# A change to a kernel

A Trainium2 kernel in Tile. Each change is traced through the code before it is run; then its result is given, and at the end why.

## The kernel

This version passes the check below. Parts that the changes do not touch are left out, as marked.

~~~python
import math
from collections import deque
from contextlib import ExitStack, contextmanager
from itertools import chain, cycle, islice, repeat
from types import SimpleNamespace
import concourse.bass as bass
import concourse.tile as tile
from concourse import mybir
from concourse.bass import ts
from concourse.masks import make_identity
from concourse._compat import with_exitstack
F32 = mybir.dt.float32
# ... lines 13 to 18 left out
P = 128
B, L, D = 64, 64, 256
NT = B * L
CH = 512
NCH = NT // CH
KD = D // P
# ... lines 25 to 28 left out
def setup(ctx, tc, a):
    nc = tc.nc
    g = SimpleNamespace(nc=nc, tc=tc, a=a)
    const = ctx.enter_context(tc.tile_pool(name="const", bufs=1))
    g.ident = const.tile([P, P], F32, name="ident")
    make_identity(nc, g.ident)
# ... lines 35 to 58 left out
    before = g.psum
# ... lines 60 to 103 left out
def conditioned_scan(g, keep, loads, between):
# ... lines 105 to 108 left out
    with tc.tile_pool(name="cv", bufs=1) as cvp:
# ... lines 110 to 131 left out
        with tc.tile_pool(name="scan", bufs=1) as sp, tc.tile_pool(name="conv", bufs=2) as cp2:
# ... lines 133 to 142 left out
            for c in range(NCH // 2):
                chunks = (c, c + NCH // 2)
                convs = []
                for h in range(2):
                    conv = cp2.tile([P, KD, CB, L], F32, name=f"conv{h}")
                    for q in range(2):
                        ps = bank(g, (P, 4, KD, L), tag="acc")
                        for j in range(4):
                            nc.tensor.transpose(ps[:, j], cv[:, chunks[h] * CB + q * 4 + j, :], g.ident)
# ... lines 152 to 157 left out
                got = []
                for i, (lhs, rhs) in enumerate(((w.Wp[:, :, 0:N], convs), (w.Wp[:, :, N : 2 * N], convs), (w.Ws, xs))):
# ... lines 160 to 168 left out
                    got.append(t)
                sB, sC, sU = got
# ... lines 171 to 177 left out
def attention_loads(g, pool, raw):
# ... lines 179 to 181 left out
    HK, HV = w.H * w.K, w.H * w.V
# ... lines 183 to 191 left out
    w.Wout = pool.tile([P, HV // P, D], F32, name="Wout")
    return w
def attention_weights(g, pool, raw, w):
    nc, a = g.nc, g.a
    HK, HV = w.H * w.K, w.H * w.V
# ... lines 197 to 201 left out
    W, Wo, bo = w.raw, w.Wo, w.bo
    ps = bank(g)
    for k in range(KD):
        nc.tensor.transpose(ps[:, ts(k, P)], w.Wo2[:, ts(k, P)], g.ident)
    nc.scalar.copy(Wo.rearrange("p k n -> p (k n)"), ps[:, :D])
    ps = bank(g)
    for k in range(KD):
        nc.tensor.matmul(ps, Wo[:, k, :], W[:, k, : 2 * HK], start=(k == 0), stop=(k == KD - 1))
    evict(nc, 0, w.Wqkv, ps)
    ps = bank(g, (P, HV // P, L))
    for i in range(HV // P):
        for k in range(KD):
            nc.tensor.matmul(ps[:, i, :], W[:, k, 2 * HK + i * P : 2 * HK + (i + 1) * P], Wo[:, k, :L], start=(k == 0), stop=(k == KD - 1))
    evict(nc, 1, w.Wv, ps)
    ps = bank(g)
    for i in range(W.shape[2] // P):
        for k in range(KD):
            nc.tensor.matmul(ps[:, i : i + 1], W[:, k, ts(i, P)], bo[:, k : k + 1], start=(k == 0), stop=(k == KD - 1))
    nc.vector.tensor_copy(w.b, ps[:, : W.shape[2] // P])
    some = raw.tile([P, KD + 1], F32, name="some")
    nc.vector.tensor_scalar(some[:, :KD], bo, 0.0, None, ALU.not_equal)
    nc.vector.tensor_reduce(some[:, KD:], some[:, :KD], AX.X, ALU.add)
    ps = bank(g)
# ... lines 225 to 242 left out
def value_weights(g, w, v, out, scale=1.0):
    nc = g.nc
    for i in range(0, w.H // 2, 2):
        ps = bank(g, (P, 2, D), tag="acc")
        for j in range(2):
            for r in range(2):
                rows = slice(r * L, (r + 1) * L)
                nc.tensor.matmul(ps[rows, j, :], v(i + j, rows), w.Wout[rows, i + j, :], start=True, stop=True)
        nc.vector.tensor_scalar(out[:, i : i + 2, :], ps, scale, None, ALU.mult)
def attention(g, wa, cs, beside, close_banks, spare, c, ones):
# ... lines 253 to 257 left out
    rows = spare[:, n : 2 * n].rearrange("p (u i n) -> p u i n", i=2, n=P)
# ... lines 259 to 263 left out
    for i in range(NT // CH // 2):
        ps = bank(g, (P, 2, 2, P), tag="acc")
        for j in range(4):
            nc.tensor.transpose(ps[:, j // 2, j % 2], cs2[:, ts(i * 4 + j, P)], g.ident)
        evict(nc, 1, rows[:, ts(i, 2)], ps)
    close_banks()
    (some,) = nc.values_load_multi_w_load_instructions(wa.any, min_val=0, max_val=D)[1]
    with tc.If(some > 0), pairs_of_banks(g):
        c = c.rearrange("p (i d) -> p i d", d=D)
        bv = lambda i, r: wa.bv[r, i : i + 1].to_broadcast([L, L])
        made = iter((lambda: value_weights(g, wa, bv, c, 1.0 / L),))
        attend(g, wa, cs2, units, lambda u, i: ones, c, made, ())
# ... lines 276 to 280 left out
def unit(pool, i, q=None):
    v = SimpleNamespace()
    v.q = pool.tile([P, 2, 2, CB // 2, 4, L], F32, name=f"q{i}") if q is None else q
    v.k = pool.tile([P, 2, 2, CH // 2], F32, name=f"k{i}")
    return v
def project(g, wa, cs2, u, v, part):
    nc = g.nc
    UT = CH // 2
    HK = wa.H * wa.K
# ... lines 290 to 292 left out
    ps = [bank(g, (P, 2, UT)) for _ in range(2)]
    for hg in groups:
        for h in range(2):
            W = wa.Wqkv[half(h), i * HK + hg * P : i * HK + (hg + 1) * P]
            nc.tensor.matmul(ps[h][:, hg, :], W, cs2[half(h), ts(u, UT)], start=True, stop=True)
# ... lines 298 to 310 left out
def attend(g, wa, cs2, units, keys, M, beside, last):
    nc, tc = g.nc, g.tc
    H = wa.H
    HK = H * wa.K
# ... lines 315 to 319 left out
    with (
        tc.tile_pool(name="at2", bufs=2) as p2,
        tc.tile_pool(name="at3", bufs=3) as p3,
    ):
        def scores(v, h, i):
# ... lines 325 to 334 left out
            for r in range(2):
                m = mx.rearrange("p (hg r i) -> p r hg i", r=2, i=4)[:, r]
                nc.vector.tensor_reduce(m, ps[r], AX.X, ALU.max)
                nc.vector.tensor_tensor(
                    E.rearrange("p (hg r i) n -> p r hg i n", r=2, i=4)[:, r],
                    ps[r],
                    m.unsqueeze(3).to_broadcast([P, 2, 4, L]),
# ... lines 342 to 347 left out
            nc.gpsimd.tensor_mul(E, E, z.unsqueeze(2).to_broadcast([P, H, L]))
# ... lines 349 to 413 left out
def ternary(g, pool, w, ones, name, wq):
# ... lines 415 to 418 left out
    def pieces():
# ... lines 420 to 430 left out
    return wq, s[:, 0:1], pieces()
# ... lines 432 to 438 left out
    w.w2q, w.m2, two = ternary(g, pool, w.w2, ones, "w2", room[:, n:])
# ... lines 440 to 450 left out
        ps = bank(g)
# ... lines 452 to 457 left out
def ffn0(g, w, steps, loads):
# ... lines 459 to 466 left out
    with (
        tc.tile_pool(name="f1", bufs=1) as p1,
        tc.tile_pool(name="f2", bufs=2) as p2,
        tc.tile_pool(name="f3", bufs=3) as p3,
    ):
        w1q, m1, w2q, m2, ys, d = w.w1q, w.m1, w.w2q, w.m2, w.ys, w.d
        sums, roots = {}, {}
        def square_sums(x, n, at, **kw):
            for t in range(T):
                junk = p1.tile([P, n], BF16, name=f"junk{n}")
                nc.scalar.activation(junk, x[:, t, :], AF.Square, accum_out=sums[at[0]][:, at[1], t : t + 1], **kw)
# ... lines 478 to 498 left out
        def weighted(x, add, wn, n):
            st = p3.tile([P, 3, T], F32, name=f"st{n}")
            am, sc, back = (st[:, i, :] for i in range(3))
            wide = wn.unsqueeze(1).to_broadcast([P, T, n])
            if add is None:
# ... lines 504 to 525 left out
        def product(p, v, turn_):
            xs = p2.tile([P, KD, PT, B], F32, name="xs")
            nc.gpsimd.tensor_tensor(
                xs, xt[:, :, ts(p, PT), :], ys.unsqueeze(2).to_broadcast([P, KD, PT, B]), ALU.mult
# ... lines 530 to 536 left out
            nc.vector.tensor_tensor(gm, ps, d.unsqueeze(1).to_broadcast([P, T, D]), ALU.mult)
# ... lines 538 to 573 left out
        def down(p, v, turn_):
            po = bank(g, (P, KD, TP), tag="acc")
            for t in range(T):
# ... lines 577 to 581 left out
                for k in range(KD):
                    nc.tensor.transpose(po[:, k, ts(t, P)], o[:, ts(k, P)], g.ident)
# ... lines 584 to 588 left out
        for turn_ in range(NP + depth):
# ... lines 590 to 595 left out
            for i, (stage, late) in enumerate(stages):
                if i % 2 == 0:
                    next(more, None)
# ... lines 599 to 629 left out
def rnn(g, w, hs):
# ... lines 631 to 633 left out
    order = lambda ins: g.tc.stamp_issue_order_token(ins.ins, "recurrence")
    def ahead(t0, ps):
        for o in range(KD):
            ins = nc.tensor.matmul(
# ... lines 638 to 644 left out
            order(ins)
            for k in range(KD):
                ins = nc.tensor.matmul(
# ... lines 648 to 654 left out
                order(ins)
    for t0 in range(0, L, TB):
        now = g.steps.tile([P, KD, TB, B], F32, name="steps")
        ahead(t0, now)
        for t in range(t0, t0 + TB):
            for k in range(KD):
                prev = hs[:, k, :, t - 1] if t else g.condT[:, k, :]
                for o in range(KD):
                    ins = nc.tensor.matmul(
                        now[:, o, t - t0, :],
                        w.Wh[:, k, ts(o, P)],
                        prev,
                        start=False,
                        stop=(k == KD - 1),
                        skip_group_check=True,
                    )
                    order(ins)
            nc.scalar.activation(hs[:, :, :, t], now[:, :, t - t0, :], AF.Tanh)
            yield
def mamba_weights(g, pool):
    nc, a = g.nc, g.a
    w = SimpleNamespace()
    w.I = a["m_xproj"].shape[0]
    w.S = a["m_A_log"].shape[1]
    w.R = a["m_W_dt"].shape[0]
    w.NI = w.I // P
    w.Win = pool.tile([P, KD, 2 * w.I], F32, name="Win")
    nc.sync.dma_start(w.Win, a["m_W_in"].rearrange("(k p) n -> p k n", p=P))
    w.Wxp = pool.tile([P, w.NI, w.R + 2 * w.S], F32, name="Wxp")
    nc.sync.dma_start(w.Wxp, a["m_xproj"].rearrange("(k p) n -> p k n", p=P))
    w.Wdt = pool.tile([w.R, w.I], F32, name="Wdt")
    nc.sync.dma_start(w.Wdt, a["m_W_dt"])
    w.Wout = pool.tile([P, w.NI, D], F32, name="mWout")
    nc.sync.dma_start(w.Wout, a["m_W_out"].rearrange("(k p) n -> p k n", p=P))
    w.taps = pool.tile([P, w.NI, 4], F32, name="taps")
    nc.sync.dma_start(w.taps, a["m_conv_w"].rearrange("(k p) n -> p k n", p=P))
    w.col = pool.tile([P, 3, w.NI], F32, name="mcol")
    for i, n in enumerate(("m_conv_b", "m_b_dt", "m_D")):
        nc.sync.dma_start(w.col[:, i, :], a[n].rearrange("(k p) -> p k", p=P))
    w.A = pool.tile([P, w.NI, w.S], F32, name="A")
    nc.sync.dma_start(w.A, a["m_A_log"].rearrange("(k p) n -> p k n", p=P))
    return w
MID, END = "mid", "end"
def mamba(g, w, hs, beside):
    nc, tc = g.nc, g.tc
    NI, S, R = w.NI, w.S, w.R
    W = R + 2 * S
    C0 = R + S
    assert C0 % 32 == 0 and S <= 32
    NB = 2
    PI = 2
    STEPS = NI // PI * S
    LEFT = 40
    BESIDE = 56
    BESIDE_LAST = 72
    hs2 = hs.rearrange("p k b t -> p k (b t)")
    seq = lambda t: t.rearrange("p (b l) -> p b l", l=L)
    with (
        tc.tile_pool(name="m1", bufs=1) as p1,
        tc.tile_pool(name="m2", bufs=2) as p2,
        tc.tile_pool(name="m3", bufs=3) as p3,
        tc.tile_pool(name="m5", bufs=5) as p5,
        tc.tile_pool(name="mps", bufs=1, space=PSUM) as pp,
    ):
        A = p1.tile([P, NI, S], F32, name="negA")
        nc.scalar.activation(A, w.A, AF.Exp)
        nc.vector.tensor_scalar(A, A, -1.0, None, ALU.mult)
        tags = cycle(("mp", "yp0", "yp1", "cb"))
        one = lambda: pp.tile([P, CH], F32, tag=next(tags), name="mp")
        g.psum, g.tag = pp, "mq"
        dAs = [pp.tile([P, CB, L], F32, name=f"dA{i}") for i in range(3)]
        for t in dAs:
            nc.vector.memset(t[:, :, 0:1], 0.0)
        rows = 2 * 32 + S
        parts = [p1.tile([rows, CH], BF16, name=f"parts{i}") for i in range(2)]
        for t in parts:
            nc.gpsimd.memset(t, 0.0)
        unit = p1.tile([P, 2], F32, name="unit")
        for i in range(2):
            nc.gpsimd.memset(unit[:, i : i + 1], 1.0 - 2.0 * i)
        pick = p1.tile([rows, S], BF16, name="pick")
        nc.gpsimd.memset(pick, 0.0)
        for i in range(3):
            r = slice(i * 32, i * 32 + S)
            nc.vector.tensor_copy(pick[r, :], g.identb[r, r])
        def head(c, v):
            tok = ts(c, CH)
            v.xc = p2.tile([P, NI, CH], F32, name="xc")
            v.delta, v.dx, v.sz, v.ready = [], [], [], 0
            v.dbc = p1.tile([W, CH], F32, name="dbc")
            v.parts = parts[c % 2]
            for i in range(NI):
                ps = one()
                for k in range(KD):
                    nc.tensor.matmul(ps, w.Win[:, k, ts(i, P)], hs2[:, k, tok], start=(k == 0), stop=(k == KD - 1))
                    if k == 0:
                        yield MID
                acc = v.xc[:, i, :]
                nc.scalar.activation(acc, ps, AF.Identity, bias=w.col[:, 0, i : i + 1], scale=w.taps[:, i, 3:4])
                for s in range(1, 4):
                    to = seq(acc)[:, :, s:]
                    nc.vector.scalar_tensor_tensor(
                        to, seq(ps)[:, :, : L - s], w.taps[:, i, 3 - s : 4 - s], to, ALU.mult, ALU.add
                    )
                yield
            nc.scalar.activation(v.xc, v.xc, AF.Silu)
            yield
            ps = one()
            for i in range(NI):
                nc.tensor.matmul(ps[:W, :], w.Wxp[:, i, :], v.xc[:, i, :], start=(i == 0), stop=(i == NI - 1))
                if i < NI - 1:
                    yield MID
            nc.scalar.copy(v.dbc, ps[:W, :])
            v.B = tc.dram_tile((S, CH), F32, name=f"B{c}")
            nc.sync.dma_start(v.B, v.dbc[R : R + S, :])
            r = slice(C0, W)
            nc.scalar.copy(v.parts[32 : 32 + S, :], ps[r, :])
            nc.vector.tensor_sub(ps[r, :], ps[r, :], v.parts[32 : 32 + S, :])
            nc.scalar.copy(v.parts[0:S, :], ps[r, :])
            nc.vector.tensor_sub(v.parts[64 : 64 + S, :], ps[r, :], v.parts[0:S, :])
            yield
            for i0 in range(0, NI, PI):
                z, u = (p3.tile([P, PI, CH], F32, name=n) for n in ("delta", "dx"))
                v.delta.append(z)
                v.dx.append(u)
                t2, t3 = (p1.tile([P, PI, CH], F32, name=n) for n in ("t2", "t3"))
                for i in range(PI):
                    ps = one()
                    nc.tensor.matmul(ps, w.Wdt[:, ts(i0 + i, P)], v.dbc[:R, :], start=True, stop=True)
                    nc.scalar.activation(z[:, i, :], ps, AF.Relu, bias=w.col[:, 1, i0 + i : i0 + i + 1])
                    nc.scalar.activation(u[:, i, :], ps, AF.Abs, bias=w.col[:, 1, i0 + i : i0 + i + 1])
                    yield
                nc.scalar.activation(u, u, AF.Exp, scale=-1.0)
                nc.scalar.activation(t2, u, AF.Identity, bias=unit[:, 0:1])
                nc.scalar.activation(t3, t2, AF.Identity, bias=unit[:, 1:2])
                yield
                e = nc.gpsimd if c else nc.vector
                e.tensor_sub(u, t3, u)
                yield
                nc.scalar.activation(t2, t2, AF.Ln)
                e.tensor_add(z, z, t2)
                e.tensor_sub(z, z, u)
                e.tensor_mul(u, z, v.xc[:, i0 : i0 + PI, :])
                v.ready += PI
                yield
        def gates(c, v, i0):
            sz = p2.tile([P, PI, CH], F32, name="sz")
            v.sz.append(sz)
            for i in range(PI):
                ps = one()
                for k in range(KD):
                    nc.tensor.matmul(ps, w.Win[:, k, ts(NI + i0 + i, P)], hs2[:, k, ts(c, CH)], start=(k == 0), stop=(k == KD - 1))
                    if k == 0:
                        yield MID
                nc.scalar.copy(sz[:, i, :], ps)
                if i < PI - 1:
                    yield
            nc.scalar.activation(sz, sz, AF.Silu)
            yield
        def spread_b(v, n):
            t = p2.tile([P, NB, CH], F32, name="Bn")
            nc.sync.dma_start(t, v.B[n : n + NB, :].partition_broadcast(P))
            return t
        def spread_c(v, n):
            t = pp.tile([P, CH], F32, name="cb")
            nc.tensor.matmul(t, pick[:, n : n + 1].to_broadcast([rows, P]), v.parts, start=True, stop=True)
            return t
        def finish(c, v, i0, yT):
            for i in range(PI):
                ps = one()
                for t in range(CH // P):
                    nc.tensor.transpose(ps[:, ts(t, P)], yT[i][:, t, :], g.ident)
                y = v.xc[:, i0 + i, :]
                nc.vector.scalar_tensor_tensor(y, y, w.col[:, 2, i0 + i : i0 + i + 1], ps, ALU.mult, ALU.add)
                nc.gpsimd.tensor_mul(y, y, v.sz[i0 // PI][:, i, :])
                yield
        def project(c, v):
            nonlocal others
            x = p2.tile([P, KD, CH], F32, name="x")
            nc.sync.dma_start(x, g.x[:, :, ts(c, CH)])
            to = x if c + 1 < NCH else hs2[:, :, :CH]
            yield
            for k in range(KD):
                ps = one()
                for i in range(NI):
                    nc.tensor.matmul(ps, w.Wout[:, i, ts(k, P)], v.xc[:, i, :], start=(i == 0), stop=(i == NI - 1))
                    if i % 2 and i < NI - 1:
                        yield MID
                nc.vector.tensor_add(to[:, k, :], x[:, k, :], ps)
                yield
            nc.sync.dma_start(g.x[:, :, ts(c, CH)], to)
            if c + 1 < NCH:
                for _ in others:
                    pass
                others = beside(c, x)
        vs = [SimpleNamespace(ready=0) for _ in range(NCH)]
        hbs, decays = {}, {}
        Bn = None
        def inputs(s):
            nonlocal Bn
            c, j = divmod(s, STEPS)
            p, n = divmod(j, S)
            if n % NB == 0:
                Bn = spread_b(vs[c], n)
            hb = hbs[s] = p5.tile([P, PI, CH], F32, name="hb")
            nc.gpsimd.tensor_mul(hb, vs[c].dx[p], Bn[:, n % NB, :].unsqueeze(1).to_broadcast([P, PI, CH]))
        def decay(s):
            c, j = divmod(s, STEPS)
            p, n = divmod(j, S)
            decays[s] = [dAs[(s * PI + i) % len(dAs)] for i in range(PI)]
            for i in range(PI):
                nc.scalar.activation(
                    decays[s][i][:, :, 1:],
                    seq(vs[c].delta[p][:, i, :])[:, :, 1:],
                    AF.Exp,
                    scale=A[:, p * PI + i, n : n + 1],
                )
        for _ in head(0, vs[0]):
            pass
        tags = repeat("mp")
        AHEAD = 2
        LAST = NCH * STEPS
        for s in range(AHEAD):
            inputs(s)
        decay(0)
        cb = spread_c(vs[0], 0)
        urgent, pieces, others = iter(()), iter(()), iter(())
        mid = None
        def turn():
            nonlocal mid
            got = next(pieces, None) if mid else next(urgent, END)
            if got is END:
                got = next(pieces, None)
            mid = got
        for s in range(LAST):
            c, j = divmod(s, STEPS)
            p, n = divmod(j, S)
            now = vs[c]
            if j == 0:
                ahead = head(c + 1, vs[c + 1]) if c + 1 < NCH else iter(())
                pieces = chain(pieces, gates(c, now, 0), islice(ahead, 3 * NI + PI + 4), gates(c, now, PI), ahead)
                left = 0
            if n == 0:
                yp = [pp.tile([P, CH // P, P], F32, name=f"yp{i}") for i in range(PI)]
            hb, dA = hbs.pop(s), decays.pop(s)
            for i in range(PI):
                h = hb[:, i, :]
                ins = nc.vector.tensor_tensor_scan(h, dA[i].rearrange("p b l -> p (b l)"), h, 0.0, ALU.mult, ALU.add)
                tc.stamp_issue_order_token(ins.ins, "state")
            ins = nc.vector.tensor_tensor(hb, hb, cb.unsqueeze(1).to_broadcast([P, PI, CH]), ALU.mult)
            tc.stamp_issue_order_token(ins.ins, "state")
            if s + AHEAD < LAST:
                ca, ja = divmod(s + AHEAD, STEPS)
                while vs[ca].ready <= ja // S * PI:
                    turn()
                inputs(s + AHEAD)
            if s + 1 < LAST:
                decay(s + 1)
                cb = spread_c(vs[(s + 1) // STEPS], (s + 1) % S)
            for i in range(PI):
                for t in range(CH // P):
                    nc.tensor.matmul(
                        yp[i][:, t, :],
                        hb[:, i, ts(t, P)],
                        g.ident,
                        start=(n == 0 and t == 0),
                        stop=(n == S - 1 and t == CH // P - 1),
                        is_transpose=True,
                        skip_group_check=True,
                    )
            if n == S - 1:
                yT = [p1.tile([P, CH // P, P], F32, name=f"yT{i}") for i in range(PI)]
                for i in range(PI):
                    nc.scalar.copy(yT[i], yp[i])
                urgent = chain(urgent, finish(c, now, p * PI, yT))
                if j == STEPS - 1:
                    urgent = chain(urgent, project(c, now))
            while left < (j + 1) * LEFT // STEPS:
                left += 1
                turn()
            most = BESIDE if c + 1 < NCH else BESIDE_LAST
            for _ in range((j + 1) * most // STEPS - j * most // STEPS):
                next(others, None)
        for _ in chain(urgent, pieces, others):
            pass
    return hs2[:, :, :CH]
NE = 8
TT = CH // P
TR = 256
HR = TR // 2
NHT = NE
EARLY = 8
assert EARLY * TR <= NT - NE * (TR - 1)
def top2_masks(g, pool, sel, rank, n, first_rank):
    nc = g.nc
    first = pool.tile([P, n, NE], F32, name="first")
    second = pool.tile([P, n, NE], F32, name="second")
    m = pool.tile([P, n], F32, name="m")
    rk = rank.unsqueeze(1).to_broadcast([P, n, NE])
    wide = lambda t: t.unsqueeze(2).to_broadcast([P, n, NE])
    for i, to in enumerate((first, second)):
        nc.vector.tensor_reduce(m, sel, AX.X, ALU.max)
        nc.vector.tensor_tensor(to, sel, wide(m), ALU.is_equal)
        nc.vector.tensor_tensor(to, to, rk, ALU.mult)
        r = m if i else first_rank
        nc.vector.tensor_reduce(r, to, AX.X, ALU.max)
        nc.vector.tensor_tensor(to, to, wide(r), ALU.is_equal)
        if i == 0:
            nc.vector.scalar_tensor_tensor(sel, first, -3e38, sel, ALU.mult, ALU.add)
    return first, second
WT, TOK, RANK, RW = D, D + 2, D + 3, D + 4
def regions(g, pool):
    nc, tc = g.nc, g.tc
    n = 2
    fill = pool.tile([P, n, RW], F32, name="fill")
    nc.gpsimd.memset(fill, 0.0)
    for i in range(0, P, TR // n):
# ... lines 972 to 980 left out
        rows = NE * chunks * CH
# ... lines 982 to 1017 left out
class Routing:
    def __init__(self, g, pool, x, name, chunks, lots):
# ... lines 1020 to 1023 left out
        self.sent, self.made = [], []
# ... lines 1025 to 1027 left out
        self.before = tile([P, P], BF16, "before")
# ... lines 1029 to 1050 left out
    def choose(self, t0, sel, tags, work):
# ... lines 1052 to 1054 left out
        wide = lambda t: t.unsqueeze(1).to_broadcast([P, n, NE])
# ... lines 1056 to 1062 left out
        by = lambda t: t.rearrange("p t e -> p e t")
# ... lines 1064 to 1067 left out
        nc.vector.tensor_tensor(by(front), mine, self.seen.unsqueeze(2).to_broadcast([P, NE, n]), ALU.add)
        nc.vector.tensor_add(self.seen, self.seen, upto[:, :, n - 1])
        yield
        ps = bank(self.g, (P, n, NE))
        nc.tensor.matmul(ps, self.before, both, start=True, stop=False)
        nc.tensor.matmul(ps, self.ones, front, start=False, stop=True)
        at = work.tile([P, n, NE], F32, name="at")
# ... lines 1075 to 1082 left out
    def free(self, i, name, done):
# ... lines 1084 to 1087 left out
        tc.stamp_issue_order_token(i, name)
# ... lines 1089 to 1093 left out
    def send(self, c, rows):
        c -= self.c0
        for t in range(TT):
            for j in range(2):
# ... lines 1098 to 1101 left out
                self.free(i.ins, "in", self.sent)
            yield
    def read(self, out, row, n, sent=None):
        i = self.g.nc.sync.dma_start(out, self.x[bass.ds(row, n), :].rearrange("(s p) d -> p s d", p=P))
        if sent:
            self.free(i.ins, "in", [])
        self.after(i.ins, sent or self.sent)
    def give(self, to, y):
# ... lines 1110 to 1112 left out
        self.free(i.ins, "out", self.made)
    def fetch(self, c, rows):
# ... lines 1115 to 1117 left out
        self.after(i.ins, self.made)
    def listed(self, work, out, parts):
# ... lines 1120 to 1122 left out
        for at, n, rows, lo, hi, row in parts:
            big = lambda name: work.tile([P, n, NE], F32, name=f"{name}{n}")
            tall = lambda t: t.unsqueeze(1).to_broadcast([P, n, NE])
# ... lines 1126 to 1151 left out
        ps = bank(self.g, (P, NE))
        total = work.tile([P, NE], BF16, name="total")
        nc.vector.tensor_copy(total, self.seen)
        nc.tensor.matmul(ps, self.ones, total, start=True, stop=True)
# ... lines 1156 to 1168 left out
    def early(self, pool):
# ... lines 1170 to 1172 left out
        with self.g.tc.tile_pool(name=f"{self.name}_table0", bufs=1) as work:
# ... lines 1174 to 1177 left out
            nc.vector.tensor_tensor(full, n.unsqueeze(2).to_broadcast([P, NE, nk]), full, ALU.is_ge)
# ... lines 1179 to 1186 left out
    def tiles(self, pool):
        nc = self.g.nc
        ntl = self.ntl - (EARLY if self.taken is not None else 0)
        out = self.tables(pool, ntl + NHT, "tiles")
        with self.g.tc.tile_pool(name=f"{self.name}_table", bufs=1) as work:
# ... lines 1192 to 1196 left out
            nc.vector.tensor_tensor(unit, n.unsqueeze(2).unsqueeze(3).to_broadcast([P, NE, 2, nk]), unit, ALU.is_gt)
# ... lines 1198 to 1201 left out
            if self.taken is not None:
# ... lines 1203 to 1216 left out
def turns(queue):
    while True:
        while queue and next(queue[0], END) is END:
            queue.popleft()
        yield
def scores(g, work, W, x, bias=None, one=False):
    nc = g.nc
    ps = bank(g)
    for k in range(KD):
        nc.tensor.matmul(ps[:NE, :], W[:, k, :], x[:, k, :], start=(k == 0), stop=(k == KD - 1))
    s = work.tile([P, 2, CH // 2], F32, name="up").rearrange("p a (b l) -> p (a b) l", l=L)[:NE]
    pb = ps[:NE, :].rearrange("e (b l) -> e b l", l=L)
    if bias is None:
        nc.scalar.copy(s, pb)
    else:
        nc.vector.tensor_tensor(s, pb, bias.unsqueeze(2).to_broadcast([NE, CB, L]), ALU.add)
# ... lines 1233 to 1236 left out
    for t in range(TT):
        nc.tensor.transpose(pt[:, t, :], s2[:, ts(t, P)], g.ident[:NE, :NE])
    return pt
TILE = "tile"
class Experts:
    def __init__(self, g, pools, packed):
        self.g, self.packed = g, packed
        self.p2, self.p3, self.py, self.pw = pools
    def run(self, sections):
# ... lines 1246 to 1261 left out
        def turn(v):
            S = v.S
            ps = bank(g, (P, KD, TR))[:, :, : v.rows]
            for s in range(S):
                for k in range(KD):
                    nc.tensor.transpose(ps[:, k, ts(s, P)], v.x[:, s, ts(k, P)], g.ident)
            v.xT = self.p2.tile([P, KD, TR], F32, name="gxT")[:, :, : v.rows]
            nc.vector.tensor_copy(v.xT, ps)
            pick = self.p2.tile([P, TR // P, 2], F32, name="pick")[:, :S]
            nc.vector.tensor_scalar(pick[:, :, 0], v.x[:, :, RANK], v.rank, None, ALU.is_equal)
            nc.vector.tensor_scalar(pick[:, :, 1], v.x[:, :, RANK], v.rank, None, ALU.not_equal)
            v.to = self.py.tile([P, TR // P], mybir.dt.int32, name="to")[:, :S]
            at = self.p2.tile([P, TR // P], F32, name="at")[:, :S]
            nc.vector.tensor_scalar(at, v.x[:, :, RANK], 0.0, 2.0 * TR * v.i, ALU.is_equal, ALU.mult)
            nc.vector.tensor_add(at, at, v.x[:, :, TOK])
            nc.vector.tensor_add(v.to, at, pick[:, :, 1])
            nc.vector.tensor_mul(pick, pick, v.x[:, :, WT : WT + 2])
            v.wt = self.p2.tile([P, TR // P], F32, name="wt")[:, :S]
            nc.vector.tensor_reduce(v.wt, pick, AX.X, ALU.add)
        def down(v):
            y = self.py.tile([P, TR // P, D], F32, name="gy")
            po = [bank(g, (P, D), tag="acc") for _ in range(v.S)]
            parts = [self.parts(v, s) for s in range(v.S)]
            n = len(parts[0])
            for s, i in [(s, i) for s in range(v.S) for i in range(n - 1)] + [(s, n - 1) for s in range(v.S)]:
                h, w = parts[s][i]
# ... lines 1288 to 1299 left out
        tiles = order()
# ... lines 1301 to 1319 left out
def in_order(tc, ap, engines, most):
    ins, values = tc.nc.values_load_multi_w_load_instructions(
# ... lines 1322 to 1325 left out
        skip_runtime_bounds_check_because="the table's entries are made from counts and lie in these bounds",
    )
    for i in ins:
        tc.keep_in_program_order(i)
    return values[0]
class Gelu(Experts):
# ... lines 1332 to 1339 left out
        ps = bank(self.g, (P, n, TR))[:, :, : v.rows]
# ... lines 1341 to 1346 left out
    def parts(self, v, s):
        return [(v.h[:, j, ts(s, P)], v.w2[:, j, :]) for j in range(self.H // P)]
class Swiglu(Experts):
# ... lines 1350 to 1380 left out
    def parts(self, v, s):
        got = [(v.h[:, i, ts(s, P)], v.w3[:, i, :]) for i in range(self.full)]
        r = ts(s, P // 2)
        return got + [(v.h[r, self.full, ts(s, P)], v.w3[r, self.full, :])]
MLOT = NCH // 2
class Mixture:
    SENDS = {4: (0,), 5: (1,), 6: (2, 3)}
    def __init__(self, g, pool, shared, x):
# ... lines 1389 to 1401 left out
        ps = bank(g)
# ... lines 1403 to 1408 left out
        self.made = g.tc.dram_tile((NT, D), F32, name="shared_rows")
# ... lines 1410 to 1422 left out
    def choose(self, i, work):
# ... lines 1424 to 1429 left out
        nc.vector.tensor_tensor(sel, s, self.rb.unsqueeze(1).to_broadcast([P, n, NE]), ALU.add)
# ... lines 1431 to 1446 left out
        wide = lambda t: t.unsqueeze(2).to_broadcast([P, n, 2])
# ... lines 1448 to 1450 left out
    def send(self, c, work, pool, x=None):
        g, nc = self.g, self.g.nc
        if x is None:
# ... lines 1454 to 1456 left out
        rows = pool.tile([P, TT, RW], F32, name="rows")
        nc.gpsimd.tensor_copy(rows[:, :, D:], self.tags[:, ts(c, TT), :])
        for half in range(2):
            ps = bank(g, (P, 2, D))
            for t in range(2):
                for k in range(KD):
                    nc.tensor.transpose(ps[:, t, ts(k, P)], x[:, k, ts(half * 2 + t, P)], g.ident)
# ... lines 1464 to 1466 left out
    def shared(self, c, x, work):
# ... lines 1468 to 1470 left out
        for u in range(2):
            xu = x[:, :, ts(u, UT)]
            h = work.tile([P, NS, UT], F32, name="sh")
            for w in (self.s1, self.s3):
                for i in range(NS):
# ... lines 1476 to 1479 left out
                    if i % 2:
                        to = h[:, i - 1 : i + 1, :]
                        if w is self.s1:
# ... lines 1483 to 1488 left out
                if w is self.s1:
# ... lines 1490 to 1499 left out
            to = self.made[c * CH + u * UT : c * CH + (u + 1) * UT, :]
# ... lines 1501 to 1509 left out
    def fetch(self, c, rows, work):
        self.g.nc.sync.dma_start(rows, self.made[ts(c, CH), :].rearrange("(t p) d -> p t d", p=P))
        got = work.tile([P, TT, 2, D], F32, name="rows2")
        self.routings[c // MLOT].fetch(c, got)
        return got
    def combine(self, rows, got):
        for j in range(2):
            self.g.nc.vector.tensor_add(rows, rows, got[:, :, j, :])
class Gate:
# ... lines 1519 to 1525 left out
        self.rows = {}
        self.sends = deque()
    LOT = 1
    def chunk(self, c, rows, work, work2):
        g, nc = self.g, self.g.nc
        x = work2.tile([P, KD, CH], F32, name="x2T")
        for k in range(KD):
            ps = bank(g)
            for t in range(TT):
                nc.tensor.transpose(ps[:, ts(t, P)], rows[:, t, ts(k, P)], g.ident)
# ... lines 1536 to 1539 left out
        self.rows[c] = rows
# ... lines 1541 to 1560 left out
def mixtures(g, mix, x, weights, out, last, work, close):
    nc, tc = g.nc, g.tc
    some = lambda pieces, n: deque(islice(pieces, n), 0)
    def tiles_on(tiles, n, *beside):
        at = 0
        for mark in tiles:
            n -= mark is TILE
# ... lines 1568 to 1570 left out
            for pieces, many in beside:
                some(pieces, int(at * many) - int((at - 1) * many))
    with ExitStack() as ctx:
# ... lines 1574 to 1580 left out
        tiles = Gelu(g, (q2, q3, qy, first), weights[0]).run(
            [(moe0, lambda: mix.tables, n, NHT, None), (moe1, lambda: tables1[0], n, NHT, None)]
        )
        n += NHT
        next(tiles)
# ... lines 1586 to 1594 left out
        pw, p2, p3, py = pool("gw", Swiglu.AHEAD + 1), pool("g2", 2), pool("g3", 3), pool("gy", 4)
        pg, close_pg = scoped(tc, "gate", side="right")
        pg2, close_pg2 = scoped(tc, "gate2", side="right", bufs=2)
        def gates(chunks):
            got = {}
            def fetch(c):
                rows = pg.tile([P, TT, RW], F32, name=f"x2_{c % MLOT}")
                got[c] = rows, mix.fetch(c, rows[:, :, :D], pg2)
# ... lines 1603 to 1605 left out
            for c in chunks:
# ... lines 1607 to 1609 left out
                rows, routed = got.pop(c)
# ... lines 1611 to 1628 left out
        next(tiles2)
# ... lines 1630 to 1647 left out
    rows = [pl.tile([P, TT, 2, D], F32, name=f"rows3_{c}") for c in range(NCH)]
    for c in range(NCH):
        routing.fetch(c, rows[c])
    for c in range(NCH):
        x, got = xs[c], rows[c]
        nc.vector.tensor_add(got[:, :, 0, :], got[:, :, 0, :], got[:, :, 1, :])
        for k in range(KD):
            po = bank(g, tag="acc")
            for t in range(TT):
                nc.tensor.transpose(po[:, ts(t, P)], got[:, t, 0, ts(k, P)], g.ident)
# ... lines 1658 to 1661 left out
def scoped(tc, name, side=None, bufs=1):
    stack = ExitStack()
    kw = {"side": side} if side else {}
    return stack.enter_context(tc.tile_pool(name=name, bufs=bufs, **kw)), stack.close
@with_exitstack
def tile_adaln_attn_ffn_d2(ctx: ExitStack, tc: tile.TileContext, a: dict, out: bass.AP):
# ... lines 1668 to 1676 left out
    def loads():
# ... lines 1678 to 1681 left out
        g.nc.sync.dma_start(w_attn.Wout, a["WoutT"].rearrange("(k p) n -> p k n", p=P))
# ... lines 1683 to 1689 left out
    rows = regions(g, p_fill)
# ... lines 1691 to 1695 left out
    pieces = ffn0_prepared(g, p_ffn0, p_temp, w_ffn0)
    spare = hs.rearrange("p k b t -> p (k b t)")
    attention(g, w_attn, cs, pieces, close_banks, spare, w_ffn0.room, w_ffn0.ones)
# ... lines 1699 to 1789 left out
~~~

## The check

Each version is built for the chip and then run in the instruction-level simulator with its race detector on. The run must end, and the outputs must be finite and agree with the reference within bounds. A version can fail by a data race, a semaphore race, a deadlock, NaN or inf, wrong values, a read of memory that it has not written, or a refusal by the build. The simulator fills memory that was never written with NaN and refuses most reads of bytes that still belong to an earlier tile. Tile gives a tile its slot at its first write; tiles of one tag take their slots in the order in which the code first writes them, while other ready work may be reordered; a deadlock over slots is found when the kernel is built.

## Change 1, to the kernel above

~~~diff
--- before.py
+++ after.py
@@ -737,6 +737,12 @@
         for i in range(3):
             r = slice(i * 32, i * 32 + S)
             nc.vector.tensor_copy(pick[r, :], g.identb[r, r])
+        class Ordered:
+            def __getattr__(self, name):
+                def made(*args, **kw):
+                    tc.stamp_issue_order_token(getattr(nc.tensor, name)(*args, **kw).ins, "pieces")
+                return made
+        pe = Ordered()
         def head(c, v):
             tok = ts(c, CH)
             v.xc = p2.tile([P, NI, CH], F32, name="xc")
@@ -746,7 +752,7 @@
             for i in range(NI):
                 ps = one()
                 for k in range(KD):
-                    nc.tensor.matmul(ps, w.Win[:, k, ts(i, P)], hs2[:, k, tok], start=(k == 0), stop=(k == KD - 1))
+                    pe.matmul(ps, w.Win[:, k, ts(i, P)], hs2[:, k, tok], start=(k == 0), stop=(k == KD - 1))
                     if k == 0:
                         yield MID
                 acc = v.xc[:, i, :]
@@ -761,7 +767,7 @@
             yield
             ps = one()
             for i in range(NI):
-                nc.tensor.matmul(ps[:W, :], w.Wxp[:, i, :], v.xc[:, i, :], start=(i == 0), stop=(i == NI - 1))
+                pe.matmul(ps[:W, :], w.Wxp[:, i, :], v.xc[:, i, :], start=(i == 0), stop=(i == NI - 1))
                 if i < NI - 1:
                     yield MID
             nc.scalar.copy(v.dbc, ps[:W, :])
@@ -780,7 +786,7 @@
                 t2, t3 = (p1.tile([P, PI, CH], F32, name=n) for n in ("t2", "t3"))
                 for i in range(PI):
                     ps = one()
-                    nc.tensor.matmul(ps, w.Wdt[:, ts(i0 + i, P)], v.dbc[:R, :], start=True, stop=True)
+                    pe.matmul(ps, w.Wdt[:, ts(i0 + i, P)], v.dbc[:R, :], start=True, stop=True)
                     nc.scalar.activation(z[:, i, :], ps, AF.Relu, bias=w.col[:, 1, i0 + i : i0 + i + 1])
                     nc.scalar.activation(u[:, i, :], ps, AF.Abs, bias=w.col[:, 1, i0 + i : i0 + i + 1])
                     yield
@@ -803,7 +809,7 @@
             for i in range(PI):
                 ps = one()
                 for k in range(KD):
-                    nc.tensor.matmul(ps, w.Win[:, k, ts(NI + i0 + i, P)], hs2[:, k, ts(c, CH)], start=(k == 0), stop=(k == KD - 1))
+                    pe.matmul(ps, w.Win[:, k, ts(NI + i0 + i, P)], hs2[:, k, ts(c, CH)], start=(k == 0), stop=(k == KD - 1))
                     if k == 0:
                         yield MID
                 nc.scalar.copy(sz[:, i, :], ps)
@@ -817,13 +823,13 @@
             return t
         def spread_c(v, n):
             t = pp.tile([P, CH], F32, name="cb")
-            nc.tensor.matmul(t, pick[:, n : n + 1].to_broadcast([rows, P]), v.parts, start=True, stop=True)
+            pe.matmul(t, pick[:, n : n + 1].to_broadcast([rows, P]), v.parts, start=True, stop=True)
             return t
         def finish(c, v, i0, yT):
             for i in range(PI):
                 ps = one()
                 for t in range(CH // P):
-                    nc.tensor.transpose(ps[:, ts(t, P)], yT[i][:, t, :], g.ident)
+                    pe.transpose(ps[:, ts(t, P)], yT[i][:, t, :], g.ident)
                 y = v.xc[:, i0 + i, :]
                 nc.vector.scalar_tensor_tensor(y, y, w.col[:, 2, i0 + i : i0 + i + 1], ps, ALU.mult, ALU.add)
                 nc.gpsimd.tensor_mul(y, y, v.sz[i0 // PI][:, i, :])
@@ -837,7 +843,7 @@
             for k in range(KD):
                 ps = one()
                 for i in range(NI):
-                    nc.tensor.matmul(ps, w.Wout[:, i, ts(k, P)], v.xc[:, i, :], start=(i == 0), stop=(i == NI - 1))
+                    pe.matmul(ps, w.Wout[:, i, ts(k, P)], v.xc[:, i, :], start=(i == 0), stop=(i == NI - 1))
                     if i % 2 and i < NI - 1:
                         yield MID
                 nc.vector.tensor_add(to[:, k, :], x[:, k, :], ps)
~~~

### Trace

1. The hunks, in order.
- Hunk 1 adds the class `Ordered` and the object `pe`. `pe.<name>(...)` calls `nc.tensor.<name>(...)`, stamps its `.ins` with the token `"pieces"`, and returns nothing.
- Hunk 2, `head`: the `Win` matmuls into `ps = one()` go through `pe`.
- Hunk 3, `head`: the `Wxp` matmuls into `ps[:W, :]` go through `pe`.
- Hunk 4, `head`: the `Wdt` matmul into `ps` goes through `pe`.
- Hunk 5, `gates`: the `Win` gate matmuls into `ps` go through `pe`.
- Hunk 6, `spread_c`: the matmul into the PSUM tile `cb` goes through `pe`. In `finish`, the four transposes into `ps` do the same.
- Hunk 7, `project`: the `Wout` matmuls into `ps` go through `pe`.
No shape, operand, index, pool, tag or `start`/`stop` flag changes. PSUM tags touched: `mp`, `cb`, and, during `head(0)`, `yp0` and `yp1`.

2. The wrapper. `Ordered` defines no attributes, so `pe.matmul` reaches `__getattr__` with `name = "matmul"` and `pe.transpose` with `name = "transpose"`. `nc` and `tc` are bound at the top of `mamba`. Does any converted site use the result? Each of the seven is a bare statement, so the `None` from `made` is dropped.

3. The stamp. The call has the form of `order = lambda ins: g.tc.stamp_issue_order_token(ins.ins, "recurrence")`, which `rnn` applies to TensorE matmuls. Does `.ins` exist on the result of `nc.tensor.transpose`? The Trainium skill, "TensorE: Matmul & The Clock Gate", states that a PE transpose is a MATMUL in transpose mode against the identity. The builder's return value for it is not printed. Both uses of the stamp, `"recurrence"` on TensorE and `"state"` on VectorE, put instructions of one engine under one name in the order written. The new token fits that use: all its instructions are TensorE's.

4. The name. Is `"pieces"` already a token? The printed tokens are `"recurrence"`, `"state"`, and whatever `Routing.free` passes on from `"in"` and `"out"`. The variable `pieces` is a Python name, unrelated to the string. The body of `beside` is left out; `pe` is local to `mamba`, so nothing there is stamped through it.

5. Written order in `head(0)`. `tags = cycle(("mp", "yp0", "yp1", "cb"))` gives tile 0 `mp`, tile 1 `yp0`, tile 2 `yp1`, tile 3 `cb`, tile 4 `mp` again, with one slot per tag. `gates(c, now, 0)` and `gates(c, now, PI)` with `PI = 2` point to `NI = 4`; the input shape is left out. Then the four `Win` groups take the four tags, the `Wxp` group takes `mp`, and the four `Wdt` matmuls take `yp0`, `yp1`, `cb`, `mp`. Can a stamped matmul sit behind one that needs it? The `Wxp` group needs `mp` freed by the activation and three `scalar_tensor_tensor` reads of group 0, and `v.xc` after the Silu. All of these follow from groups 0 to 3, which are earlier in the chain. Each `Wdt` matmul needs `v.dbc`, copied from the `Wxp` group. Every need points backward.

6. Steady state, step 0. `tags = repeat("mp")` now sends every `one()` to one slot. Before the loop, `cb = spread_c(vs[0], 0)` takes the `cb` slot once the third `Wdt` tile has been read by Relu and Abs. At `s = 0` the scans run, then `tensor_tensor(hb, hb, cb...)` reads `cb(0)`, then `spread_c` writes `cb(1)`, then the unstamped `yp` matmuls, then `turn()`. The first turn finds `urgent` empty, pulls `gates(0, now, 0)`, stamps the `k == 0` matmul into `mp` and yields `MID`.

7. The open group. With `KD = 2` that group may stay open across a step: `k = 0` on `mp`, then `cb(2)` at `s = 1`, then `k = 1` with `start=False`. Does the `start=True` of `cb(2)` clear the group's bits? The Trainium skill, "PSUM — Partial Sum Buffer", states that a first matmul clears the bits only in the bank that holds its output, on the quadrants it writes. `cb` and `mp` are live tiles of `[P, CH]` fp32, 2 KiB per partition, a bank each. The `yp` tiles are `[P, 4, 128]` fp32, also whole banks. The sum in `mp` survives.

8. A cycle through `mp`? A second tile of `mp` first written while a group is open would need the slot that the open tile holds, and the chain would put the closing matmul behind it. `turn` decides this: `got = next(pieces, None) if mid else next(urgent, END)`. If `pieces` yielded `MID`, `mid` is truthy and `pieces` resumes, so `urgent` cannot open a tile.

9. The other direction needs care. `project` runs in `urgent` and yields `MID` at `i = 1`. Then `mid = MID`, and the next turn pulls `pieces`, not `urgent`. If `pieces` opens an `mp` tile there, its matmul is written between `i = 1` and `i = 2` of the `Wout` group. That tile needs the slot, which frees only after `nc.vector.tensor_add(to[:, k, :], x[:, k, :], ps)`, which needs `i = 2` and `i = 3`. Unstamped, the scheduler can issue those first. Stamped, they stand behind the blocked matmul.

10. Run it for `c = 1`. At `j = STEPS - 1` of chunk 0, `urgent` gains `finish` (2 yields) and `project`. With `LEFT = 40` and `STEPS = 2S`, the last step makes at most two turns for `S = 16`: `31*40//32 = 38`, so turns 39 and 40 take both `finish` pieces. At `j = 0` of chunk 1, `pieces = chain(pieces, gates(c, now, 0), ...)`. The next turn gives the first `yield` of `project`. The one after writes `Wout` `i = 0, 1` into `mp` tile X and yields `MID`. The third pulls `pieces`.

11. What does `pieces` hold then? Chunk 0 supplied two `gates` of 4 yields each, and `head(1)` with 8 + 1 + 3 + 1 + 2·5 = 23 yields, 31 in all. Of the 40 turns, 4 went to `finish`, so 36 were free and the old pieces are used up. The third turn therefore enters `gates(1, now, 0)`: `ps = one()` is tile Y of `mp`, and its `k == 0` matmul is stamped after X's `i = 1`. It yields `MID`, the next turn writes `k = 1` and the copy, `mid` becomes `None`, and `urgent` resumes with X's `i = 2, 3`.

12. The chain reads X0, X1, Y0, Y1, X2, X3. Y0 needs the single `mp` slot of the `bufs=1` pool. X holds it until the `tensor_add` after X3. X2 may not issue before Y1, which follows Y0. The cycle depends on no timing, and only the new token closes it: without it X2 and X3 pass the slotless Y0.

13. Remaining sites. `finish` completes each tile between yields, and `spread_c` needs only the earlier read of `cb`. Neither adds a fault.

14. Forecast. The cycle of step 12 holds on every schedule from the first `project`, and slot deadlocks are found at build time, before any value is computed. A missing `.ins` on the transpose is possible but unsupported. The build is expected to report a deadlock over the `mp` slot.

Verdict before the run: it deadlocks (chance of passing: 6 in 100).

### Result

The version deadlocked.

~~~text
DeadlockException: Deadlock detected!
Tile x_9404 (needed by I-9405, InstDMACopy from kernel.py::840) is waiting for a slot of tag 'x' (without tag= or offset=, a tile's tag is its name) of pool 'm2' (bufs=2); all of that tag's slots are held by x_7619, x_8503.
Tile mp_7661 (needed by I-7662, InstMatmult from kernel.py::743) is waiting for a slot of tag 'mp' (without tag= or offset=, a tile's tag is its name) of pool 'mps' (bufs=1); all of that tag's slots are held by mp_7638.
Tile Bn_7843 (needed by I-7844, InstDMACopy from kernel.py::822) is waiting for a slot of tag 'Bn' (without tag= or offset=, a tile's tag is its name) of pool 'm2' (bufs=2); all of that tag's slots are held by Bn_7729, Bn_7791.
Tile hb_7751 (needed by I-7752, InstTensorTensor from kernel.py::866) is waiting for a slot of tag 'hb' (without tag= or offset=, a tile's tag is its name) of pool 'm5' (bufs=5); all of that tag's slots are held by hb_7646, hb_7666, hb_7690, hb_7710, hb_7731.
If the tiles on a line above must be live at the same time, raise bufs= for their tag or give some of them another tag.
  line 1792, in kernel: with tile.TileContext(nc) as tc:
~~~

## Trying a fix

Steps 9 to 12 found it: line 743 is the stamped call; `mp_7638` fits the open `Wout` tile X, `mp_7661` (I-7662) tile Y. The `x`, `Bn` and `hb` lines fit work queued behind. `turn` must resume whichever queue yielded `MID`, keeping every stamp.

~~~diff
--- before.py
+++ after.py
@@ -886,9 +886,11 @@
         cb = spread_c(vs[0], 0)
         urgent, pieces, others = iter(()), iter(()), iter(())
-        mid = None
+        mid, rush = None, True
         def turn():
-            nonlocal mid
-            got = next(pieces, None) if mid else next(urgent, END)
+            nonlocal mid, rush
+            rush = rush or not mid
+            got = next(urgent, END) if rush else next(pieces, None)
             if got is END:
+                rush = False
                 got = next(pieces, None)
             mid = got
~~~

An open group now resumes in its own queue, so X2 and X3 precede Y0 and each `mp` tile is finished before the next opens. The turns spent stay equal; `project` only ends earlier, which frees `xc` sooner. The final drain takes `urgent` first, but the last chunk's gates, likely eight yields, are done by then. The left-out `beside` and an unseen wait on the longer TensorE chain remain the risk; a pass is likely. Chance of passing: 85 in 100.

The patched version passed the check.

The run confirms the repair in the simulator; the patched version was not run on a chip. The patch cures the fault with the `"pieces"` stamps intact, and only puts off the turns of `pieces` that fell inside an open `Wout` group. The last drain, `chain(urgent, pieces, others)`, does not look at `mid`; that no `pieces` group is open there rests on the left-out input shapes.

## Why change 1 failed

A tile waits while all slots of its tag are held, as the message shows. An order token on interleaved groups is therefore safe on a one-slot tag only if each tile's last use needs nothing that stands behind the next tile's first write.

On a chip. The build stops while the instructions are being ordered, so no program exists and nothing reaches a chip.

The trace in hindsight. Step 9 decided it: a `MID` from `project` hands the next turn to `pieces`. Steps 10 to 12 followed it to the cycle, and the result bears them out. Two steps overstate, without harm to the verdict. Step 3 counts two uses of the stamp, but `Routing.free` is a third, as step 4 notes. Step 13 says that `spread_c` needs only the earlier read of `cb`, but it also needs `v.parts`, which `head` writes earlier in the code.

The counts hold for `NI = 4` and `S = 16`, on which steps 5, 6 and 9 to 12 rested and which were inferred because the input shapes are not printed. Step 4 rested on the left-out body of `beside`. The result settles the doubt of steps 3 and 14: the build reached ordering, so the transpose's result has `.ins`. The pass of the patched version, which keeps the stamped transposes, agrees.

To carry over. When a change pins the issue order of matmuls from interleaved generators that share a PSUM tag, list the written order and check that the last use of each tile needs nothing pinned behind the first write of the tile that waits for its slot. With one slot that is the next tile of the tag. Test the resume logic for a mid-group yield from each generator in turn.
